# A change to a kernel

A Trainium2 kernel in Tile. Each change is traced through the code before it is run; then its result is given, and at the end why.

## The inputs

From the reference program:

~~~python
kernel_name = 'mk_adj_preln_d2_adj_512_a450c2'
def setup_inputs(seed: int = 0):
    np.random.seed(seed)
    _w = jnp.asarray
    def _rec_inputs():
        import jax
        import jax.numpy as jnp
        _gk = jax.random.key(seed)
        x = -0.0002928 + 1 * jax.random.normal(jax.random.fold_in(_gk, 1), (128, 128, 512), jnp.float32)
        _a = jax.random.bernoulli(jax.random.fold_in(_gk, 2), 0.03125, (128, 128, 128))
        _a = jnp.logical_or(_a, jnp.swapaxes(_a, -1, -2))
        _a = jnp.logical_or(_a, jnp.eye(128, dtype=bool))
        _af = _a.astype(jnp.float32)
        _af = _af * jax.random.uniform(jax.random.fold_in(_gk, 3), (128, 128, 128), jnp.float32, 0.05, 1)
        adj = _af
        _nm = jnp.ones((128, 128), dtype=bool)
        nodemask = jnp.where(_nm, 1.0, 0.0).astype(jnp.float32)
        return x, adj, nodemask
    x, adj, nodemask = _rec_inputs()
    def _L0_gnn_setup():
        import jax, jax.numpy as jnp
        import numpy as np
        B, N, DIN, DOUT, K = (4, 2048, 512, 512, 3)
        key = jax.random.key(seed)
        ks = jax.random.split(key, 8)
        X = jax.random.normal(ks[0], (B, N, DIN), dtype=jnp.float32)
        A = jax.random.uniform(ks[1], (B, N, N), dtype=jnp.float32)
        Wv = jax.random.normal(ks[2], (DIN, DOUT), dtype=jnp.float32) * 0.02
        bv = jax.random.normal(ks[3], (DOUT,), dtype=jnp.float32) * 0.02
        aw = jax.random.normal(ks[4], (2 * DOUT, 1), dtype=jnp.float32) * 0.05
        ab = jax.random.normal(ks[5], (1,), dtype=jnp.float32) * 0.05
        Wk = jax.random.normal(ks[6], (K, DIN, DOUT), dtype=jnp.float32) * 0.02
        bk = jax.random.normal(ks[7], (K, DOUT), dtype=jnp.float32) * 0.02
        return {'X': X, 'A': A, 'Wv': Wv, 'bv': bv, 'aw': aw, 'ab': ab, 'Wk': Wk, 'bk': bk}
    _L0_gnn_all = _L0_gnn_setup()
    _L0_gnn_in = {k: v for k, v in _L0_gnn_all.items() if k in ('Wv', 'bv', 'aw', 'ab', 'Wk', 'bk', )}
    del _L0_gnn_all
    def _L1_gnn_setup():
        import jax, jax.numpy as jnp
        import numpy as np
        B, N, IN_DIM, ATT_DIM = (2, 8192, 512, 512)
        key = jax.random.key(seed)
        k1, k2, k3, k4 = jax.random.split(key, 4)
        X = jax.random.normal(k1, (B, N, IN_DIM), dtype=jnp.float32)
        adj = jax.random.uniform(k2, (B, N, N), dtype=jnp.float32)
        mask = jnp.ones((B, N), dtype=jnp.float32)
        Wqk = jax.random.normal(k3, (IN_DIM, 2 * ATT_DIM), dtype=jnp.float32) / np.sqrt(IN_DIM)
        Wv = jax.random.normal(k4, (IN_DIM, IN_DIM), dtype=jnp.float32) / np.sqrt(IN_DIM)
        return {'X': X, 'adj': adj, 'mask': mask, 'Wqk': Wqk, 'Wv': Wv}
    _L1_gnn_all = _L1_gnn_setup()
    _L1_gnn_in = {k: v for k, v in _L1_gnn_all.items() if k in ('Wqk', 'Wv', )}
    del _L1_gnn_all
    return {
        "x": x,
        "adj": adj,
        "nodemask": nodemask,
        "L0_gnn_Wv": _L0_gnn_in["Wv"],
        "L0_gnn_bv": _L0_gnn_in["bv"],
        "L0_gnn_aw": _L0_gnn_in["aw"],
        "L0_gnn_ab": _L0_gnn_in["ab"],
        "L0_gnn_Wk": _L0_gnn_in["Wk"],
        "L0_gnn_bk": _L0_gnn_in["bk"],
        "L1_gnn_Wqk": _L1_gnn_in["Wqk"],
        "L1_gnn_Wv": _L1_gnn_in["Wv"],
    }
~~~

## The kernel

This version passes the check below.

~~~python
from contextlib import ExitStack
import concourse.bass as bass
import concourse.tile as tile
from concourse import mybir
from concourse.masks import make_identity
from concourse._compat import with_exitstack
FP = mybir.dt.float32
AF = mybir.ActivationFunctionType
OP = mybir.AluOpType
AX = mybir.AxisListType
@with_exitstack
def kernel_body(
    ctx: ExitStack,
    tc: tile.TileContext,
    x: bass.AP,
    adj: bass.AP,
    nodemask: bass.AP,
    wv0: bass.AP,
    bv0: bass.AP,
    aw: bass.AP,
    ab: bass.AP,
    wk: bass.AP,
    bk: bass.AP,
    wqk: bass.AP,
    wv1: bass.AP,
    out: bass.AP,
):
    nc = tc.nc
    B, N, D = x.shape
    K = wk.shape[0]
    P = 128
    DC = D // P
    HC = DC // 2
    HD = D // 2
    G = 2
    S32 = 32
    Q = P // S32
    NP = B // G
    EPS = 1e-5
    assert N == P and B <= P and B % G == 0 and D == 4 * P and K == 3
    const = ctx.enter_context(tc.tile_pool(name="const", bufs=1))
    loads = ctx.enter_context(tc.tile_pool(name="loads", bufs=3))
    front = ctx.enter_context(tc.tile_pool(name="front", bufs=2))
    small = ctx.enter_context(tc.tile_pool(name="small", bufs=3))
    ps_m = ctx.enter_context(tc.tile_pool(name="ps_m", bufs=4, space=bass.MemoryType.PSUM))
    ps_t = ctx.enter_context(tc.tile_pool(name="ps_t", bufs=4, space=bass.MemoryType.PSUM))
    setup_ctx = ExitStack()
    setup = setup_ctx.enter_context(tc.tile_pool(name="setup", bufs=1))
    late = {}
    def bcast(ap, offset, n):
        return bass.AP(tensor=ap.tensor, offset=ap.offset + offset, ap=[[0, P], [1, n]])
    xg, ag = {}, {}
    def load(p):
        s = slice(p * G, (p + 1) * G)
        xg[p] = loads.tile([P, G, D], FP, name="xg")
        nc.sync.dma_start(xg[p], x[s].rearrange("b n d -> n b d"))
        ag[p] = loads.tile([P, G, N], FP, name="ag")
        nc.sync.dma_start(ag[p], adj[s].rearrange("b n m -> n b m"))
    nc.scalar.preload_act_table_set("natural_log_exp_and_others")
    load(0)
    uctx = ExitStack()
    upool = uctx.enter_context(tc.tile_pool(name="upool", bufs=1))
    aw_bc = upool.tile([P, 2, D], FP, name="aw_bc")
    nc.sync.dma_start(aw_bc.rearrange("p a d -> p (a d)"), bcast(aw, 0, 2 * D))
    wv0_sb = upool.tile([P, DC, D], FP, name="wv0_sb")
    nc.sync.dma_start(wv0_sb, wv0.rearrange("(c p) o -> p c o", p=P))
    bv_bc = upool.tile([P, D], FP, name="bv_bc")
    nc.sync.dma_start(bv_bc, bcast(bv0, 0, D))
    ab_bc = setup.tile([P, 1], FP, name="ab_bc")
    nc.sync.dma_start(ab_bc, bcast(ab, 0, 1))
    nm = setup.tile([B, N], FP, name="nm")
    nc.sync.dma_start(nm, nodemask)
    def block0(pool, name, kh, nh):
        t = pool.tile([P, K, HC, HD], FP, name=name)
        for k in range(K):
            src = wk[k, kh * HD:(kh + 1) * HD, nh * HD:(nh + 1) * HD]
            nc.sync.dma_start(t[:, k], src.rearrange("(c p) o -> p c o", p=P))
        return t
    b11 = block0(const, "b11", 0, 0)
    b12 = block0(setup, "b12", 0, 1)
    b22 = block0(const, "b22", 1, 1)
    b21 = block0(const, "b21", 1, 0)
    bk_bc = []
    for k in range(K):
        bk_bc.append(setup.tile([P, D], FP, name=f"bk{k}_bc"))
        nc.sync.dma_start(bk_bc[k], bcast(bk, k * D, D))
    load(1)
    e = {}
    for kh in range(2):
        for nh in range(2):
            pool = setup if (kh, nh) == (0, 1) else const
            e[kh, nh] = pool.tile([P, HC, 2, HD], FP, name=f"e{kh}{nh}")
            src = wv1[kh * HD:(kh + 1) * HD, nh * HD:(nh + 1) * HD]
            nc.sync.dma_start(e[kh, nh][:, :, 1, :], src.rearrange("(c p) o -> p c o", p=P))
    ident = const.tile([P, P], FP, name="ident")
    make_identity(nc, ident)
    eps = const.tile([P, 1], FP, name="eps")
    nc.vector.memset(eps, EPS)
    def spread(dst, col):
        nc.tensor.transpose(dst, col.to_broadcast([P, P]), ident)
    u_bc = const.tile([P, 2, D], FP, name="u_bc")
    ucol = setup.tile([P, 2, DC], FP, name="ucol")
    ccol = setup.tile([P, 2], FP, name="ccol")
    for a in range(2):
        for c in range(DC):
            junk = front.tile([P, D], FP, name="junk", bufs=1)
            nc.vector.scalar_tensor_tensor(junk, wv0_sb[:, c, :], 1.0, aw_bc[:, a, :],
                                           op0=OP.mult, op1=OP.mult, accum_out=ucol[:, a, c:c + 1])
        pu = ps_t.tile([P, DC, P], FP, name="pt")
        for c in range(DC):
            spread(pu[:, c, :], ucol[:, a, c:c + 1])
        nc.vector.tensor_copy(u_bc[:, a, :], pu.rearrange("p c i -> p (c i)"))
        junk = front.tile([P, D], FP, name="junk", bufs=1)
        nc.vector.scalar_tensor_tensor(junk, bv_bc, 1.0, aw_bc[:, a, :],
                                       op0=OP.mult, op1=OP.mult, accum_out=ccol[:, a:a + 1])
    cz = const.tile([P, 1], FP, name="cz")
    nc.vector.tensor_scalar(cz, ccol[:, 0:1], ccol[:, 1:2], ab_bc, op0=OP.add, op1=OP.add)
    maskT = const.tile([P, B], FP, name="maskT")
    wscale = const.tile([P, B], FP, name="wscale")
    pm = ps_t.tile([P, DC, P], FP, name="pt")
    nc.tensor.transpose(pm[:, 0, :B], nm, ident[:B, :B])
    nc.vector.tensor_copy(maskT, pm[:, 0, :B])
    nc.vector.tensor_scalar(wscale, maskT, float(D) ** -0.5, None, op0=OP.mult)
    def combine(b11, b12, b21, b22, name, shape):
        t = [const.tile([P] + shape, FP, name=f"{name}{i}") for i in range(1, 5)]
        nc.vector.tensor_sub(t[0], b12, b11)
        nc.vector.tensor_sub(t[1], b22, t[0])
        nc.vector.tensor_sub(t[2], b22, b12)
        nc.vector.tensor_sub(t[3], b21, t[1])
        return dict(zip((5, 6, 7, 4, 1, 2, 3), t + [b11, b21, b22]))
    right0 = combine(b11, b12, b21, b22, "t", [K, HC, HD])
    bsum = const.tile([P, D], FP, name="bsum")
    nc.vector.tensor_add(bsum, bk_bc[0], bk_bc[1])
    nc.vector.tensor_add(bsum, bsum, bk_bc[2])
    uctx.close()
    wpool = setup_ctx.enter_context(tc.tile_pool(name="wpool", bufs=2))
    right1 = {}
    def score_matrix():
        pm = [ps_m.tile([P, D], FP, name="pm") for _ in range(DC)]
        for o in range(DC):
            wt = []
            for a in range(2):
                w = wpool.tile([P, DC, P], FP, name=f"w{a}")
                at = a * D + o * P
                nc.sync.dma_start(w, wqk[:, at:at + P].rearrange("(c p) o -> p c o", p=P))
                p = ps_t.tile([P, DC, P], FP, name="pt")
                for c in range(DC):
                    nc.tensor.transpose(p[:, c, :], w[:, c, :], ident)
                t = wpool.tile([P, D], FP, name=f"wt{a}")
                (nc.vector.tensor_copy if a else nc.scalar.copy)(t, p.rearrange("p c i -> p (c i)"))
                wt.append(t)
            for c in range(DC):
                nc.tensor.matmul(pm[c], wt[0][:, c * P:(c + 1) * P], wt[1],
                                 start=(o == 0), stop=(o == DC - 1))
        for c in range(DC):
            for nh in range(2):
                nc.scalar.copy(e[c // HC, nh][:, c % HC, 0, :], pm[c][:, nh * HD:(nh + 1) * HD])
        right1.update(combine(e[0, 0], e[0, 1], e[1, 0], e[1, 1], "f", [HC, 2, HD]))
    def norm_relu(src, name, pool):
        mv = small.tile([P, G, 2], FP, name="mv")
        for j in range(G):
            st = small.tile([P, 6], FP, name="st")
            nc.vector.bn_stats(st, src[:, j, :])
            nc.vector.bn_aggr(mv[:, j, :], st)
        mean, var = mv[:, :, 0], mv[:, :, 1]
        r = small.tile([P, 6, G], FP, name="r")
        nc.scalar.activation(r[:, 0], var, AF.Ln, bias=eps)
        nc.scalar.activation(r[:, 1], r[:, 0], AF.Exp, scale=-0.5)
        nc.vector.tensor_mul(r[:, 2], r[:, 1], r[:, 1])
        nc.vector.scalar_tensor_tensor(r[:, 3], var, EPS, r[:, 2], op0=OP.add, op1=OP.mult)
        nc.vector.tensor_scalar(r[:, 4], r[:, 3], -0.5, 1.5, op0=OP.mult, op1=OP.add)
        rs = small.tile([P, 2, G], FP, name="rs")
        nc.vector.tensor_mul(rs[:, 0], r[:, 1], r[:, 4])
        nc.vector.scalar_tensor_tensor(rs[:, 1], mean, -1.0, rs[:, 0], op0=OP.mult, op1=OP.mult)
        h = pool.tile([P, G, D], FP, name=name)
        for j in range(G):
            nc.scalar.activation(h[:, j, :], src[:, j, :], AF.Relu,
                                 bias=rs[:, 1, j:j + 1], scale=rs[:, 0, j:j + 1])
        return h
    H, S, X, SX, AT, T, TT, X1, H2, X2, SX2 = ({} for _ in range(11))
    def norm0(p):
        if p + 1 < NP and p + 1 not in xg:
            load(p + 1)
        h = H[p] = norm_relu(xg[p], "h", front)
        s = S[p] = small.tile([P, G, 2], FP, name="s")
        for j in range(G):
            for a in range(2):
                junk = front.tile([P, D], FP, name="junk", bufs=1)
                nc.vector.scalar_tensor_tensor(junk, h[:, j, :], 1.0, u_bc[:, a, :], op0=OP.mult,
                                               op1=OP.mult, accum_out=s[:, j, a:a + 1])
    def transposed(h, dst):
        hv = front.tile([P, G, D], FP, name="hv", bufs=1)
        for j in range(G):
            nc.vector.transpose(hv[:, j, :], h[:, j, :])
        v = hv.rearrange("p g (c f b) -> p f (g c) b", f=Q, b=S32)
        for n in range(Q):
            for f in range(Q):
                nc.sync.dma_start(dst[f * S32:(f + 1) * S32, :, n * S32:(n + 1) * S32],
                                  v[n * S32:(n + 1) * S32, f])
    def attention(p):
        a, s = ag.pop(p), S.pop(p)
        pz = ps_t.tile([P, DC, P], FP, name="pt")
        for j in range(G):
            spread(pz[:, j, :], s[:, j, 0:1])
        z = front.tile([P, G, N], FP, name="z")
        for j in range(G):
            nc.vector.tensor_scalar(z[:, j, :], pz[:, j, :], s[:, j, 1:2], cz, op0=OP.add, op1=OP.add)
        nc.vector.scalar_tensor_tensor(z, z, 0.2, z, op0=OP.mult, op1=OP.max)
        ex = front.tile([P, G, N], FP, name="ex")
        nc.scalar.activation(ex, z, AF.Exp)
        d = small.tile([P, 2, G], FP, name="d")
        for j in range(G):
            nc.vector.scalar_tensor_tensor(ex[:, j, :], ex[:, j, :], 1.0, a[:, j, :], op0=OP.mult,
                                           op1=OP.mult, accum_out=d[:, 0, j:j + 1])
        nc.vector.tensor_scalar(d[:, 0], d[:, 0], 1e-12, None, op0=OP.add)
        nc.vector.reciprocal(d[:, 1], d[:, 0])
        t = T[p] = front.tile([P, G, N], FP, name="t")
        for j in range(G):
            nc.vector.tensor_scalar(t[:, j, :], ex[:, j, :], d[:, 1, j:j + 1], None, op0=OP.mult)
        pa = ps_t.tile([P, DC, P], FP, name="pt")
        for j in range(G):
            nc.tensor.transpose(pa[:, j, :], a[:, j, :], ident)
        AT[p] = front.tile([P, G, N], FP, name="aT", bufs=3)
        for j in range(G):
            b = p * G + j
            nc.scalar.activation(AT[p][:, j, :], pa[:, j, :], AF.Copy, scale=maskT[:, b:b + 1])
    def t_transposed(p):
        t, tt = T.pop(p), front.tile([P, G, 2, N], FP, name="tt")
        pt = ps_t.tile([P, DC, P], FP, name="pt")
        for j in range(G):
            nc.tensor.transpose(pt[:, j, :], t[:, j, :], ident)
        nc.scalar.copy(tt[:, :, 0, :], pt[:, :G, :])
        pt = ps_t.tile([P, DC, P], FP, name="pt")
        for j in range(G):
            nc.tensor.matmul(pt[:, j, :], t[:, j, :], tt[:, j, 0, :], start=True, stop=True)
        nc.scalar.copy(tt[:, :, 1, :], pt[:, :G, :])
        TT[p] = tt
    def propagate(p):
        h, tt = H.pop(p), TT.pop(p)
        for j in range(G):
            for kh in range(2):
                pt = ps_t.tile([P, HC, 2, N], FP, name="pt")
                for c in range(HC):
                    at = (kh * HC + c) * P
                    nc.tensor.matmul(pt[:, c].rearrange("p k n -> p (k n)"), h[:, j, at:at + P],
                                     tt[:, j].rearrange("p k n -> p (k n)"), start=True, stop=True)
                nc.scalar.copy(X[p][:, 1:3, j, kh].rearrange("p k c n -> p c k n"), pt)
    def left_sums(a, pool, name, width):
        s = pool.tile([P, 4] + width, FP, name=name, bufs=1)
        nc.vector.tensor_add(s[:, 0], a[1, 0], a[1, 1])
        nc.vector.tensor_sub(s[:, 1], s[:, 0], a[0, 0])
        nc.vector.tensor_sub(s[:, 2], a[0, 0], a[1, 0])
        nc.vector.tensor_sub(s[:, 3], a[0, 1], s[:, 1])
        return dict(zip((5, 6, 7, 3, 1, 2, 4),
                        [s[:, 0], s[:, 1], s[:, 2], s[:, 3], a[0, 0], a[0, 1], a[1, 1]]))
    def products(left, right):
        def product(bank, i, first):
            _, n, m = left[i].shape
            chunks = [(k, c) for k in range(n) for c in range(m // P)]
            for at, (k, c) in enumerate(chunks):
                r = right[i][:, k, c]
                nc.tensor.matmul(bank[:, :r.shape[-1]], left[i][:, k, c * P:(c + 1) * P], r,
                                 start=(first and at == 0), stop=(at == len(chunks) - 1),
                                 skip_group_check=True)
        return product
    def prepare0(p):
        a = {(j, kh): X[p][:, :, j, kh].rearrange("p k c n -> p k (c n)")
             for j in range(G) for kh in range(2)}
        SX[p] = left_sums(a, front, "sx", [K, HD])
    def strassen0(p, steps):
        product = products(SX.pop(p), right0)
        X.pop(p)
        lo, hi = bsum[:, :HD], bsum[:, HD:]
        hb = X1[p] = front.tile([P, G, D], FP, name="x1", bufs=3)
        s = front.tile([P, 4, HD], FP, name="s0", bufs=1)
        ba, bb, bc = (ps_m.tile([P, D], FP, name="pm") for _ in range(3))
        a, b, c = ba[:, :HD], bb[:, :HD], bc[:, :HD]
        product(ba, 1, True)
        nc.vector.tensor_add(s[:, 0], a, hi)
        nc.vector.tensor_add(s[:, 1], a, lo)
        product(bb, 6, True)
        nc.vector.tensor_add(s[:, 2], b, s[:, 1])
        steps[0]()
        product(bc, 7, True)
        product(bb, 5, False)
        nc.vector.tensor_add(s[:, 3], b, s[:, 0])
        nc.vector.tensor_add(hb[:, 1, HD:], c, s[:, 3])
        steps[1]()
        product(ba, 2, False)
        nc.vector.tensor_add(hb[:, 0, :HD], a, lo)
        product(bb, 3, False)
        nc.vector.tensor_add(hb[:, 0, HD:], b, s[:, 0])
        product(bc, 4, False)
        nc.vector.tensor_add(hb[:, 1, :HD], c, s[:, 2])
        xs = xg.pop(p)
        for j in range(G):
            nc.vector.scalar_tensor_tensor(hb[:, j, :], hb[:, j, :], 0.0, xs[:, j, :],
                                           op0=OP.max, op1=OP.add)
    def strassen1(p):
        product = products(SX2.pop(p), R1)
        X2.pop(p)
        yv = late["p"].tile([P, G, 2, 2, HD], FP, name="yv")
        o = [[yv[:, j, nh].rearrange("p k d -> p (k d)") for nh in range(2)] for j in range(G)]
        s = late["p"].tile([P, 3, D], FP, name="s1")
        a, b, c = (ps_m.tile([P, D], FP, name="pm") for _ in range(3))
        product(a, 1, True)
        nc.scalar.copy(s[:, 0], a)
        product(b, 6, True)
        nc.vector.tensor_add(s[:, 1], b, s[:, 0])
        product(c, 7, True)
        product(b, 5, False)
        nc.vector.tensor_add(s[:, 2], b, s[:, 0])
        nc.vector.tensor_add(o[1][1], c, s[:, 2])
        product(a, 2, False)
        nc.scalar.copy(o[0][0], a)
        product(b, 3, False)
        nc.vector.tensor_add(o[0][1], b, s[:, 0])
        product(c, 4, False)
        nc.vector.tensor_add(o[1][0], c, s[:, 1])
        return yv
    def aggregate(p, yv):
        h2, at = H2.pop(p), AT.pop(p)
        w = small.tile([P, 6, G], FP, name="w")
        for j in range(G):
            pa = ps_t.tile([P, D], FP, name="pt")
            nc.tensor.matmul(pa, at[:, j, :], h2[:, j, :], start=True, stop=True)
            junk = front.tile([P, D], FP, name="junk", bufs=1)
            b = p * G + j
            nc.vector.scalar_tensor_tensor(
                junk.rearrange("p (k d) -> p k d", k=2), pa.rearrange("p (k d) -> p k d", k=2),
                wscale[:, b:b + 1], yv[:, j, :, 0, :], op0=OP.mult, op1=OP.mult,
                accum_out=w[:, 0, j:j + 1])
        return w
    def finish(p, yv, w):
        pw = ps_t.tile([P, DC, P], FP, name="pt")
        for j in range(G):
            spread(pw[:, j, :], w[:, 0, j:j + 1])
        nc.vector.tensor_reduce(w[:, 1], pw[:, :G, :], AX.X, OP.max, negate=True)
        for j in range(G):
            ej = front.tile([P, N], FP, name="ej")
            nc.scalar.activation(ej, pw[:, j, :], AF.Exp, bias=w[:, 1, j:j + 1],
                                 accum_out=w[:, 2, j:j + 1])
        nc.vector.tensor_add(w[:, 3], w[:, 0], w[:, 1])
        nc.scalar.activation(w[:, 4], w[:, 3], AF.Exp)
        nc.vector.reciprocal(w[:, 5], w[:, 2])
        nc.vector.tensor_mul(w[:, 3], w[:, 4], w[:, 5])
        x1 = X1.pop(p)
        for j in range(G):
            o = x1[:, j, :].rearrange("p (k d) -> p k d", k=2)
            nc.vector.scalar_tensor_tensor(o, yv[:, j, :, 1, :], w[:, 3, j:j + 1], o,
                                           op0=OP.mult, op1=OP.add)
        nc.sync.dma_start(out[p * G:(p + 1) * G].rearrange("b n d -> n b d"), x1)
    def begin(p):
        X[p] = front.tile([P, K, G, 2, HC, N], FP, name="x")
        transposed(H[p], X[p][:, 0].rearrange("p j h c n -> p (j h c) n"))
    nothing = (lambda: None, lambda: None)
    norm0(0)
    begin(0)
    attention(0)
    t_transposed(0)
    propagate(0)
    prepare0(0)
    norm0(1)
    R1 = None
    W = {}
    for p in range(NP + 1):
        if p < NP:
            if p + 1 < NP:
                n = p + 1
                steps = (lambda: (begin(n), attention(n)), lambda: t_transposed(n))
            else:
                steps = nothing
            strassen0(p, steps)
            if p + 1 < NP:
                propagate(p + 1)
        if p == 0:
            score_matrix()
            setup_ctx.close()
            R1 = {i: t.rearrange("p (s c) k o -> p s c (k o)", s=1) for i, t in right1.items()}
            late["p"] = ctx.enter_context(tc.tile_pool(name="late", bufs=1))
        if p < NP:
            H2[p] = norm_relu(X1[p], "h2", late["p"])
        if p > 0:
            yv = strassen1(p - 1)
            w = aggregate(p - 1, yv)
        if p + 1 < NP:
            prepare0(p + 1)
        if p > 0:
            finish(p - 1, yv, w)
        if p < NP:
            X2[p] = late["p"].tile([P, G, 2, HC, N], FP, name="x2")
            transposed(H2[p], X2[p].rearrange("p j h c n -> p (j h c) n"))
            a = {(j, kh): X2[p][:, j, kh:kh + 1].rearrange("p k c n -> p k (c n)")
                 for j in range(G) for kh in range(2)}
            SX2[p] = left_sums(a, late["p"], "sx2", [1, HD])
        if p + 2 < NP:
            norm0(p + 2)
_INS = ['x', 'adj', 'nodemask', 'L0_gnn_Wv', 'L0_gnn_bv', 'L0_gnn_aw', 'L0_gnn_ab', 'L0_gnn_Wk',
        'L0_gnn_bk', 'L1_gnn_Wqk', 'L1_gnn_Wv']
def kernel(**inputs):
    import numpy as _np
    import concourse.bacc as _bacc
    import concourse.tile as _tile
    from concourse import mybir as _mybir
    from concourse.bass_utils import run_bass_kernel_spmd as _run
    nc = _bacc.Bacc("TRN2", target_bir_lowering=False, num_devices=1)
    arrays, args = {}, []
    for name in _INS:
        a = _np.ascontiguousarray(inputs[name])
        arrays[f"in_{name}_dram"] = a
        args.append(nc.dram_tensor(f"in_{name}_dram", a.shape, _mybir.dt.from_np(a.dtype), kind="ExternalInput").ap())
    args.append(nc.dram_tensor("out_0_dram", inputs['x'].shape, _mybir.dt.float32, kind="ExternalOutput").ap())
    with _tile.TileContext(nc) as tc:
        kernel_body(tc, *args)
    r = _run(nc, [arrays], core_ids=[0])
    return r.results[0]["out_0_dram"]
~~~

## The check

Each version is built for the chip and then run in the instruction-level simulator with its race detector on. The run must end, and the outputs must be finite and agree with the reference within bounds. A version can fail by a data race, a semaphore race, a deadlock, NaN or inf, wrong values, a read of memory that it has not written, or a refusal by the build. The simulator fills memory that was never written with NaN and refuses most reads of bytes that still belong to an earlier tile. Tile gives a tile its slot at its first write; tiles of one tag take their slots in the order in which the code first writes them, while other ready work may be reordered; a deadlock over slots is found when the kernel is built.

## Change 1, to the kernel above

~~~diff
--- before.py
+++ after.py
@@ -70,9 +70,15 @@
     nc.sync.dma_start(ab_bc, bcast(ab, 0, 1))
     nm = setup.tile([B, N], FP, name="nm")
     nc.sync.dma_start(nm, nodemask)
+    def rows(dst, w, kh):
+        for c in range(DC):
+            at = c * P + kh * HC * S32
+            nc.sync.dma_start(dst[c * S32:(c + 1) * S32],
+                              w[at:at + HC * S32].rearrange("(f a) o -> a f o", a=S32))
     def block0(pool, name, kh, nh):
         t = pool.tile([P, K, HC, HD], FP, name=name)
-        for k in range(K):
+        rows(t[:, 0], wk[0, :, nh * HD:(nh + 1) * HD], kh)
+        for k in range(1, K):
             src = wk[k, kh * HD:(kh + 1) * HD, nh * HD:(nh + 1) * HD]
             nc.sync.dma_start(t[:, k], src.rearrange("(c p) o -> p c o", p=P))
         return t
@@ -90,8 +96,7 @@
         for nh in range(2):
             pool = setup if (kh, nh) == (0, 1) else const
             e[kh, nh] = pool.tile([P, HC, 2, HD], FP, name=f"e{kh}{nh}")
-            src = wv1[kh * HD:(kh + 1) * HD, nh * HD:(nh + 1) * HD]
-            nc.sync.dma_start(e[kh, nh][:, :, 1, :], src.rearrange("(c p) o -> p c o", p=P))
+            rows(e[kh, nh][:, :, 1, :], wv1[:, nh * HD:(nh + 1) * HD], kh)
     ident = const.tile([P, P], FP, name="ident")
     make_identity(nc, ident)
     eps = const.tile([P, 1], FP, name="eps")
@@ -147,7 +152,11 @@
                 for c in range(DC):
                     nc.tensor.transpose(p[:, c, :], w[:, c, :], ident)
                 t = wpool.tile([P, D], FP, name=f"wt{a}")
-                (nc.vector.tensor_copy if a else nc.scalar.copy)(t, p.rearrange("p c i -> p (c i)"))
+                if a:
+                    nc.vector.tensor_copy(t, p.rearrange("p c i -> p (c i)"))
+                else:
+                    nc.scalar.copy(t.rearrange("p (f c a) -> p f c a", f=Q, c=DC),
+                                   p.rearrange("p c (f a) -> p f c a", f=Q))
                 wt.append(t)
             for c in range(DC):
                 nc.tensor.matmul(pm[c], wt[0][:, c * P:(c + 1) * P], wt[1],
@@ -189,14 +198,14 @@
                 nc.vector.scalar_tensor_tensor(junk, h[:, j, :], 1.0, u_bc[:, a, :], op0=OP.mult,
                                                op1=OP.mult, accum_out=s[:, j, a:a + 1])
     def transposed(h, dst):
-        hv = front.tile([P, G, D], FP, name="hv", bufs=1)
-        for j in range(G):
-            nc.vector.transpose(hv[:, j, :], h[:, j, :])
-        v = hv.rearrange("p g (c f b) -> p f (g c) b", f=Q, b=S32)
+        hv = front.tile([P, Q, G, P], FP, name="hv", bufs=1)
         for n in range(Q):
-            for f in range(Q):
-                nc.sync.dma_start(dst[f * S32:(f + 1) * S32, :, n * S32:(n + 1) * S32],
-                                  v[n * S32:(n + 1) * S32, f])
+            for c in range(DC):
+                nc.sync.dma_start(hv[c * S32:(c + 1) * S32, n],
+                                  h[n * S32:(n + 1) * S32, :, c * P:(c + 1) * P])
+        for j in range(G):
+            nc.vector.transpose(dst[:, j].rearrange("p f (n b) -> p f n b", n=Q),
+                                hv[:, :, j].rearrange("p n (f a) -> p f n a", f=Q))
     def attention(p):
         a, s = ag.pop(p), S.pop(p)
         pz = ps_t.tile([P, DC, P], FP, name="pt")
@@ -352,8 +361,7 @@
         nc.sync.dma_start(out[p * G:(p + 1) * G].rearrange("b n d -> n b d"), x1)
     def begin(p):
         X[p] = front.tile([P, K, G, 2, HC, N], FP, name="x")
-        transposed(H[p], X[p][:, 0].rearrange("p j h c n -> p (j h c) n"))
-    nothing = (lambda: None, lambda: None)
+        transposed(H[p], X[p][:, 0].rearrange("p j h c n -> p j (h c) n"))
     norm0(0)
     begin(0)
     attention(0)
@@ -362,17 +370,22 @@
     prepare0(0)
     norm0(1)
     R1 = None
-    W = {}
+    ends = []
+    def end():
+        while ends:
+            finish(*ends.pop())
     for p in range(NP + 1):
         if p < NP:
             if p + 1 < NP:
                 n = p + 1
-                steps = (lambda: (begin(n), attention(n)), lambda: t_transposed(n))
+                steps = (lambda: (begin(n), attention(n), end()), lambda: t_transposed(n))
             else:
-                steps = nothing
+                steps = (end, lambda: None)
             strassen0(p, steps)
             if p + 1 < NP:
                 propagate(p + 1)
+        else:
+            end()
         if p == 0:
             score_matrix()
             setup_ctx.close()
@@ -386,15 +399,16 @@
         if p + 1 < NP:
             prepare0(p + 1)
         if p > 0:
-            finish(p - 1, yv, w)
+            ends.append((p - 1, yv, w))
         if p < NP:
             X2[p] = late["p"].tile([P, G, 2, HC, N], FP, name="x2")
-            transposed(H2[p], X2[p].rearrange("p j h c n -> p (j h c) n"))
+            transposed(H2[p], X2[p].rearrange("p j h c n -> p j (h c) n"))
             a = {(j, kh): X2[p][:, j, kh:kh + 1].rearrange("p k c n -> p k (c n)")
                  for j in range(G) for kh in range(2)}
             SX2[p] = left_sums(a, late["p"], "sx2", [1, HD])
         if p + 2 < NP:
             norm0(p + 2)
+    end()
 _INS = ['x', 'adj', 'nodemask', 'L0_gnn_Wv', 'L0_gnn_bv', 'L0_gnn_aw', 'L0_gnn_ab', 'L0_gnn_Wk',
         'L0_gnn_bk', 'L1_gnn_Wqk', 'L1_gnn_Wv']
 def kernel(**inputs):
~~~

### Trace

1. The diff, hunk by hunk.
 - `rows` is new. It issues four DMAs, each filling 32 partitions of a weight view. `block0` uses it for k = 0 only; k = 1, 2 keep the old load.
 - The `wv1` halves of `e` now load through `rows`.
 - `score_matrix`: the copy of `wt0` permutes its columns; `wt1` is unchanged.
 - `transposed`: `hv` becomes [P, 4, G, 128]. Sixteen DMAs from `h` come first, then one DVE transpose per j straight into `dst`.
 - `begin` and the `X2` call pass a 4-D `dst`, [P, j, 4, 128].
 - `finish` is deferred through `ends` and `end`; the dead `W` goes.

2. Weight rows. `at = c * P + kh * HC * S32` gives c·128 + kh·64, and 64 rows are split `"(f a) o -> a f o"` with a = 32, giving [32, 2, 256]. The destination `dst[c * S32:(c + 1) * S32]` of `t[:, 0]` is [32, 2, 256], so shapes agree. For c = 0, kh = 0 the rows are 0..63; for c = 3, kh = 1 they are 448..511, the end of `wk[0]`. Partition c·32+a, chunk F = 2·kh+f therefore holds feature c·128 + F·32 + a. The four c slices cover all 128 partitions, so no byte is left unwritten. The `wv1` slice `[:, nh*HD:...]` also has 512 rows.

3. Does the score half of `e` follow the same feature order? The output view of `t` is `"p (f c a) -> p f c a"` and the input is `"p c (f a) -> p f c a"`: both are [128, 4, 4, 32] in the same order. So `wt[0][:, F*128 + c*32 + a]` is feature c·128 + F·32 + a, and `pm[F]` has that row on partition c·32+a. It agrees with `rows`. The instruction is a ScalarE read of PSUM into SBUF, a legal path, and `pt` is one bank (4·128·4 = 2048 bytes).

4. What must `transposed` now deliver? Channel 0 of `X[p]`, and all of `X2[p]`, need `dst[c*32+a, j, F, n*32+b] = h[n*32+b, j, c*128 + F*32 + a]`. Channels 1 and 2 of `X` come from `propagate`, which writes features (kh·2+c)·128 + partition; `block0` loads k = 1, 2 in that standard order, so those pairs stay consistent.

5. The DMAs in `transposed`: `hv[c*S32:(c+1)*S32, n]` is [32, 2, 128], and `h[n*S32:(n+1)*S32, :, c*P:(c+1)*P]` is [32, 2, 128]. Hence `hv[c*32+r, n, j, f*32+a] = h[n*32+r, j, c*128 + f*32 + a]`. For n = 0, c = 0 this moves rows 0..31, columns 0..127; for n = 3, c = 3 rows 96..127, columns 384..511. All of `hv` is written.

6. The DVE transpose. The engine transposes 32×32 blocks only, as the Trainium skill's VectorE page states. The passing version fixes the block order: `nc.vector.transpose(hv[:, j, :], h[:, j, :])` over 512 columns, read back through `(c f b)`, is right only if the k-th block of the input goes to the k-th block of the output, transposed within its own quadrant.
 The new output view is `"p f (n b) -> p f n b"`, walking f outer, n inner. The new input view is `"p n (f a) -> p n f a"`, walking n outer, f inner. Both are [128, 4, 4, 32], so a shape comparison does not tell them apart. Do the orders cancel elsewhere?

7. Run by hand. Block k = 0: output (f0, n0), input (n0, f0), right. Block k = 1: output (f = 0, n = 1), input (n = 0, f = 1). So `dst[c*32+a, j, 0, 32+b] = h[b, j, c*128 + 32 + a]`, where `h[32+b, j, c*128 + a]` is needed. Block k = 6: output (1, 2), input (1, 2) read as n = 1, f = 2, giving h rows 32..63 and feature offset 64, where rows 64..95 and offset 32 are needed. Block k = 15 is right. In general `dst[.., F, N*32+b]` holds node F·32+b and feature offset N·32+a. Only the 4 diagonal blocks of 16 are right; 12 have node group and feature group exchanged.

8. Could a consumer undo the exchange? `prepare0` flattens `X[p][:, :, j, kh]` as `"p k c n -> p k (c n)"`, and `product` takes `left[i][:, k, c*P:(c+1)*P]` as the stationary operand: chunk c is the contraction chunk, and its 128 columns become output nodes. The weights of steps 2 and 3 index chunk as feature group. Nothing swaps the two. Output row n·32+b of the channel-0 term thus sums features taken from nodes b, 32+b, 64+b and 96+b. `X2` suffers the same in both the score product and the value product. `h` values of different nodes are independent random numbers, so the error is of the size of the term itself, and finite.

9. Space and order of the rest. `hv` stays at 4·2·128·4 = 4096 bytes with one buffer. The DVE transposes wait for the sixteen DMAs through Tile's dependencies. Whether the builder refuses four-dimensional operands for this transpose cannot be seen in the printed lines; the Trainium skill does describe engine operands with a 4-D layout, and partition plus three dims fits it.

10. The deferred `finish`. p = 0: `ends` is empty. At p = 1 the pair (0, yv, w) is appended; it runs in `steps[0]` of `strassen0(2)`, before `strassen1(1)` writes the single `yv` slot, so no cycle arises there. `x1` has 3 buffers: tiles 0, 1 and 2 are at most live, and tile 2 is first written after `steps[0]`. `w` has 3 slots with one pending. The last trips: at p = 127 `steps = (end, ...)`, at p = 128 the `else: end()` runs, and the final `end()` handles 127. The lambda's `n` is called within its own trip, so late binding does no harm. Every output pair is stored once.

11. Forecast. The certain fault on every schedule is the block order in `transposed`: equal shapes, unlike loop orders. A build refusal of the transpose's operand form is possible but nothing printed shows it. No race, slot cycle or unwritten read was found. The run should end with finite outputs that disagree with the reference.

Verdict before the run: it gives wrong values (chance of passing: 5 in 100).

### Result

The version passed the check. It also gave the right result on a Trainium2 chip.

## Why change 1 passed

A near version deadlocked:

~~~text
DeadlockException: Deadlock detected!
Tile yv_16641 (needed by I-16657, InstTensorTensor from kernel.py::322) is waiting for a slot of tag 'yv' (without tag= or offset=, a tile's tag is its name) of pool 'late' (bufs=1); all of that tag's slots are held by yv_16581.
If the tiles on a line above must be live at the same time, raise bufs= for their tag or give some of them another tag.
  line 425, in kernel: with _tile.TileContext(nc) as tc:
~~~

From that version to this one:

~~~diff
--- before.py
+++ after.py
@@ -385,4 +385,6 @@
             if p + 1 < NP:
                 propagate(p + 1)
+        else:
+            end()
         if p == 0:
             score_matrix()
~~~

The tightest place is the deferred `finish`. `yv` lives in pool `late` with `bufs=1`, so each pair's reads of `yv` must be able to end before the next `strassen1` first writes it. `NP = B // G` is 64. On trips 2 to 63 `end` runs inside `strassen0`: through `attention(n), end()` or, at p = 63, through `steps = (end, lambda: None)`. Trip 64 calls no `strassen0`; there only `else: end()` finishes pair 62 before `strassen1(63)`.

The near version lacks exactly those two lines, so trip 64 is the only place it differs. `strassen1(63)` then first writes `yv` by `nc.vector.tensor_add(o[1][1], c, s[:, 2])`, matching the message's `InstTensorTensor`, while pair 62 still waits in `ends`. The message names only the slot. The rest of the cycle is likely this: `ends.pop()` takes pair 63 first, so its `pw`, tag `pt`, precedes pair 62's. Pair 63's `pw` needs the new `yv`; pair 62's release needs its own later `pw`. The deciding rule, first writes in code order within a tag, is Tile's as stated in the check.

The new block layout also agrees: output `p f n b` and input `p f n a` pair the same (f, n).

The trace in hindsight. Step 6 went wrong. It quoted the input view as `"p n (f a) -> p n f a"`; the code prints `hv[:, :, j].rearrange("p n (f a) -> p f n a", f=Q)`. Both views walk f, then n. Block k = 1 is (f = 0, n = 1) on both sides, so `dst[c*32+a, j, F, N*32+b]` receives `h[N*32+b, j, c*128 + F*32 + a]`, exactly what step 4 requires. Steps 7, 8 and 11 fall with it: all 16 blocks are right. Copying the printed string letter for letter would have shown this; the passing version does not have the fault claimed.

Step 10 reached the right line, `else: end()`, but with wrong trips. `NP = B // G` with B = 128 and G = 2 is 64, so the last trips are 63 and 64, `else: end()` handles pair 62, and the final `end()` handles pair 63. It closed the place without asking what would happen if that branch were absent, or noting that `ends.pop()` reverses two pending pairs.

To carry over. When work that reads a `bufs=1` tile is deferred, check on every trip, the last without its usual call included, that it is able to end before the tile's next first write. When a transpose is done through two rearranged views, copy both strings exactly before comparing block orders.
